# A change to a kernel

A Trainium2 kernel in raw Bass for eight cores. Each change is traced through the code before it is run; then its result is given, and at the end why.

## The inputs

From the reference program:

~~~python
kernel_name = 'mk_vit_tower_cls_d2_tok_img768_r4_a4e19a'
~~~

The reference program's inputs, by name, type and shape, before any split over the cores:

~~~text
x: float32 [16, 3, 128, 128]
cls_tok: float32 [1, 1, 192]
L0_tok_ln1_g: float32 [768]
L0_tok_ln1_b: float32 [768]
L0_tok_W: float32 [768, 192]
L0_tok_b: float32 [192]
L0_tok_ln2_g: float32 [192]
L0_tok_ln2_b: float32 [192]
L0_attn_Wq: float32 [192, 192]
L0_attn_Wk: float32 [192, 192]
L0_attn_Wv: float32 [192, 192]
L0_attn_Wo: float32 [192, 192]
L0_ffn_attn_q: float32 [4, 192, 768]
L0_ffn_attn_k: float32 [4, 192, 768]
L0_ffn_attn_v: float32 [4, 192, 768]
L0_ffn_attn_o: float32 [4, 768, 192]
L0_ffn_ffn_wi: float32 [4, 192, 768]
L0_ffn_ffn_wo: float32 [4, 768, 192]
L0_ffn_ln1: float32 [4, 192]
L0_ffn_ln2: float32 [4, 192]
L0_ffn_ln_f: float32 [192]
L0_ffn_rel_emb: float32 [32, 12]
L0_ffn_gate_w: float32 [2, 192, 8]
L0_ffn_moe_w1: float32 [2, 8, 192, 768]
L0_ffn_moe_w2: float32 [2, 8, 768, 192]
L1_attn_sc_token: float32 [1, 196, 192]
L1_attn_W_qkv: float32 [192, 576]
L1_attn_W_proj: float32 [192, 192]
L1_attn_b_proj: float32 [192]
L1_ffn_w_fc_sh: float32 [192, 192]
L1_ffn_w_proj_sh: float32 [192, 192]
L1_ffn_w1: float32 [8, 192, 192]
L1_ffn_w2: float32 [8, 192, 192]
L1_ffn_router_w: float32 [8, 192]
L1_ffn_balance_bias: float32 [8]
~~~

## The kernel

This version passes the check below. Parts that the changes do not touch are left out, as marked.

~~~python
import numpy as np
import concourse.bass as bass
from concourse import mybir
from contextlib import ExitStack
F32 = mybir.dt.float32
U32 = mybir.dt.uint32
ALU = mybir.AluOpType
ACT = mybir.ActivationFunctionType
AX = mybir.AxisListType
CORES = 8
ALL_IMAGES, SIDE, PATCH, COLORS = 16, 8, 16, 3
IMAGES = ALL_IMAGES // CORES
NP = SIDE * SIDE
N = NP + 1
T = IMAGES * N
D, D0, D1 = 192, 128, 64
PIX = PATCH * PATCH * COLORS
PJ = PIX // 128
HEADS, DH, DK = 12, 16, 64
HP = 32
HG = 128 // HP
NG = HEADS // HG
F, FC = 768, 6
FH = FC // 2
HB = HEADS // 2
LAYERS, E = 4, 8
EPS5, EPS6 = 1e-5, 1e-6
MOE_LAYERS = (1, 3)
SC = 196
SCH = SC // 2
KEYS = SC + N
KT = 3
NBUCKETS, MAX_DISTANCE = 32, 128
BK = 128 // NBUCKETS
BGROUPS = -(-N // BK)
BSPLIT = (0, (BGROUPS + 1) // 2, BGROUPS)
W = PJ * D
RING = 20
WARM_UP = 11
VEC = {}
# ... lines 41 to 46 left out
NVEC = _at
ENTRIES = [("tok", W), ("a_qv", 3 * D * 2), ("a_k", 2 * HP * HEADS), ("a_o", 2 * D)]
# ... lines 49 to 56 left out
OUTS = {name: k for k, name in enumerate(["a", *(f"{_m}{_l}" for _l in range(LAYERS) for _m in "of"), "b", "r"])}
ENTRY = {name: k for k, (name, _) in enumerate(ENTRIES)}
def bucket_one_hot():
    rel = np.arange(N - 1, -N, -1)
    nb, exact = NBUCKETS // 2, NBUCKETS // 4
    n = np.abs(rel)
    scale = np.float32(np.log(MAX_DISTANCE / exact))
    large = exact + (np.log(np.maximum(n, 1).astype(np.float32) / np.float32(exact)) / scale
                     * np.float32(nb - exact)).astype(np.int32)
    bucket = (rel > 0) * nb + np.where(n < exact, n, np.minimum(large, nb - 1))
    hot = (np.arange(NBUCKETS)[:, None] == bucket[None, :]).astype(np.float32)
    return np.concatenate([np.pad(hot, ((0, 0), (b, 0)))[:, :2 * N - 1] for b in range(BK)], 0)
def constants():
    p = np.arange(128)
    ident = p[:, None] == p[None, :]
    halves = p[:, None] % D1 == p[None, :] % D1
    causal = np.where(np.arange(N)[None, :] >= p[:, None], 1.0, 0.5)
    return np.concatenate([ident, halves, causal], 1).astype(np.float32)
def spreads():
    sel = np.zeros((E, E + E // 2, 128), np.float32)
    for e in range(E):
        sel[e, e] = 1
        sel[e, E + e // 2, e % 2 * D1:e % 2 * D1 + D1] = 1
    return sel.reshape(E, -1)
class Count:
    def __init__(self, sem, per, start=0):
        self.sem, self.per, self.start = sem, per, start
    def at(self, step, n):
        return self.start + step * self.per + n
def wait(eng, c, step, n):
    if c.at(step, n) > 0:
        eng.wait_ge(c.sem, c.at(step, n))
def vit_tower(nc, a, out):
    ctx = ExitStack()
    with ctx:
        def sb(name, shape, dt=F32):
            return ctx.enter_context(nc.sbuf_tensor(name, shape, dt))
        def sem(name):
            return ctx.enter_context(nc.semaphore(name))
        def count(name, per=1, start=0):
            return Count(sem(name), per, start)
# ... lines 98 to 139 left out
        def part(p, *shape):
            n = int(np.prod(shape))
            x = big[0:p, cut[0]:cut[0] + n]
            cut[0] += n
            assert cut[0] <= big.shape[1], cut
            names = "abcd"[:len(shape)]
            return x.rearrange(f"p ({' '.join(names)}) -> p {' '.join(names)}",
                               **dict(zip(names, shape))) if len(shape) > 1 else x
        P = part(N, 2, IMAGES, HB * N)
        PT = part(128, 2, IMAGES, HB * N)
# ... lines 150 to 153 left out
        X = part(128, PIX)
        Xn = part(128, PIX)
        Xt = part(128, PJ, 128)
        yn = part(128, D0 + 2 * D1)
        cut[0] = 0
        aP = part(128, IMAGES, NG, HG * N)
# ... lines 160 to 177 left out
        bank = ctx.enter_context(nc.psum_tensor("bank", [128, 8, 512], F32))
        def vecs(name, k=0, n=1):
            return vec[:, VEC[name][0] + k:VEC[name][0] + k + n]
        s_w = [sem(f"s_w{k}") for k in range(RING)]
# ... lines 182 to 187 left out
        c_sel = sem("c_sel")
        c_v = sem("c_v")
        c_mem = sem("c_mem")
        c_eps = sem("c_eps")
        c_cls = sem("c_cls")
        t_bias = sem("t_bias")
        t_bev = sem("t_bev")
# ... lines 195 to 271 left out
        def over(x, n):
            return x.unsqueeze(1).broadcast_to([x.shape[0], n, x.shape[1]])
        def chunks(x, n):
            return x[:, 0:n * T].rearrange("p (j t) -> p j t", j=n)
        UNITS = [(h, i) for h in range(2) for i in range(IMAGES)]
        NORMALISE_AFTER = {2: (0, 1, 2), 3: (3,)}
        BU = HB * IMAGES
        DVE_UNITS = (BU - 1,)
        AHEAD = 3
        SPREAD_BANKS = (6, 7, 2, 3)
        GROUPS = [(i, g) for i in range(IMAGES) for g in range(NG)]
        def last_use(k):
# ... lines 284 to 294 left out
            if name[:2] == "wf":
                layer = int(name[2])
                if layer in MOE_LAYERS:
                    return f_dn.sem, f_dn.at(MOE_LAYERS.index(layer), 1)
                return y_0.sem, y_0.at(OUTS[f"f{layer}"], 1)
            if name[0] == "w" and name[2] == "_":
                m, e = MOE_LAYERS.index(int(name[3])), int(name[5])
                if name[1] == "1":
                    return e_up.sem, e_up.at(m, 2 * e + 2)
# ... lines 304 to 308 left out
        def unit_and_sums(u):
            i, s = divmod(u, HB)
            return bP[:, i, 2 * s:2 * s + 2, 0:KEYS], sm[:, i, 2 * s:2 * s + 2].unsqueeze(2).broadcast_to([N, 2, KEYS])
        def undivided(u):
            return 2 * (u % HB) % HG < 2
        def transposed_bank(u):
            return 6 if u < BU - AHEAD else 2 * (u % AHEAD)
        def own_head(u, x):
            i, s = divmod(u, HB)
            h = 2 * s + x
            r = slice(h % HG * HP, (h % HG + 1) * HP)
            return yT[r, h // HG, i * N:(i + 1) * N], bank[r, 7, x * N:(x + 1) * N]
        block = ctx.enter_context(nc.Block())
        @block.sync
        def _(sp):
# ... lines 324 to 335 left out
            sp.wait_ge(r_res, 1)
            sp.dma_start(out[0:D0, :], hT[:, 0, :]).then_inc(s_out, 16)
            sp.wait_ge(r_res, 2)
            sp.dma_start(out[D0:D, :], hT[0:D1, 1, :]).then_inc(s_out, 16)
            sp.wait_ge(s_out, 32)
        NVECS = 32
        DENSE = 3
        def slot(e):
            return 2 * (e // 2 % 2) + e % 2
        def loaded(eng, name):
            k = ENTRY[name]
            eng.wait_ge(s_w[k % RING], 16 * (k // RING + 1))
            return ring[:, k % RING, :]
        @block.gpsimd
        def _(pool):
            for x, value in ((eps5, EPS5), (eps6, EPS6), (eps56, EPS5 * EPS6)):
                pool.memset(x[:, :], value).then_inc(c_eps, 1)
            pool.memset(ones[:, :], 1.0).then_inc(c_mem, 1)
            pool.memset(kz[:, :, :, :], 0.0).then_inc(c_mem, 1)
            pool.memset(v[:, :, :], 0.0).then_inc(c_v, 1)
            pool.wait_ge(c_v, 1)
            pool.memset(vp[:, :, :, DH:DH + 1], 1.0).then_inc(c_mem, 1)
            pool.iota(iot[:, :, :], [[0, IMAGES], [1, E]], base=0, channel_multiplier=0,
                      allow_small_or_imprecise_dtypes=True).then_inc(c_mem, 1)
            pool.memset(cwT[:, :], 0.0).then_inc(c_sel, 1)
            pool.memset(cw_wide[:, :, :], 0.0).then_inc(c_sel, 1)
            pool.memset(sel[:, :], 0.0).then_inc(c_sel, 1)
            pool.wait_ge(s_vec, NVECS)
            for c in range(2):
                pool.tensor_copy(hT[:, c, 0:T:N], vecs("cls", c).broadcast_to([128, IMAGES])).then_inc(c_cls, 1)
            pool.wait_ge(t_y, 1)
            pool.memset(aP[:, :, :, :], 0.0).then_inc(c_v, 1)
            def times_gain(gain, layer):
                for c in range(2):
                    pool.tensor_scalar(ug_next[:, c, :], uT[:, c, :], vecs(gain, 2 * layer + c), None,
                                       ALU.mult).then_inc(n_next.sem, 1)
            for layer in range(LAYERS):
                if layer == 0:
                    pool.wait_ge(a_s, NG * IMAGES)
                    pool.memset(kz[:, :, :, :], 0.0).then_inc(c_mem, 1)
                    wait(pool, y_0, OUTS["a"], 1)
                    pool.memset(PT[:, :, :, :], 0.0).then_inc(c_v, 1)
                if layer:
                    wait(pool, n_u, layer - 1, 4)
                else:
                    wait(pool, l_done, 1, 1)
                times_gain("t5_ln2", layer)
                def by_head(u, x, op):
                    h, i = UNITS[u]
                    p = P[:, h, i, :].rearrange("p (h k) -> p h k", h=HB)
                    return pool.tensor_tensor(p, p, x[:, i, h * HB:(h + 1) * HB].unsqueeze(2).broadcast_to([N, HB, N]), op)
                for u, (h, i) in enumerate(UNITS):
# ... lines 388 to 394 left out
                if layer + 1 < LAYERS:
                    wait(pool, n_u, layer, 2)
                    times_gain("t5_ln1", layer + 1)
                if layer in MOE_LAYERS:
                    m = MOE_LAYERS.index(layer)
                    for e in range(E):
                        wait(pool, g_bev, m, e // 3 + 1)
# ... lines 402 to 420 left out
        def _(act):
            act.dma_start(X[:, 0:PIX // 2], a["patches"][:, 0:PIX // 2]).then_inc(s_x[0], 16)
            steps = [0]
            def inverse_root(dst, src, eps, signal, scale=1.0):
                steps[0] += 1
                act.activation(dst, src, ACT.Ln, bias=eps[:, :], scale=scale).then_inc(a_step, 1)
                act.wait_ge(a_step, steps[0])
                act.activation(dst, dst, ACT.Exp, scale=-0.5).then_inc(signal.sem, 1)
# ... lines 429 to 433 left out
            for j in range(3):
                act.activation(Xt[:, j, :], bank[:, 0, j * 128:(j + 1) * 128], ACT.Identity,
                               scale=vecs("ln1_g", j), bias=vecs("ln1_b", j)).then_inc(t_xa, 1)
            wait(act, t_var, 1, 1)
            inverse_root(rs[:, :], mv[:, 1:2], eps5, t_rs)
            act.wait_ge(t_yt, 1)
            act.activation(hT[:, 0, :].rearrange("p (i n) -> p i n", n=N)[:, :, 1:N],
                           bank[:, 3, 0:128].rearrange("p (i n) -> p i n", n=NP), ACT.Identity,
                           scale=vecs("ln2_g"), bias=vecs("ln2_b")).then_inc(t_ha, 1)
            for s in range(2):
                act.wait_ge(t_bias, s + 1)
# ... lines 445 to 447 left out
            def ln_block(k):
                for c in range(2):
                    wait(act, l_xc, k, c + 1)
                    act.activation(sq[:, c, :], xc[:, c, :], ACT.Square).then_inc(l_sq.sem, 1)
                wait(act, l_var, k, 1)
                if k == 1:
                    inverse_root(rstd[:, :], bank[:, 7, 0:T], eps56, n_rs, scale=1.0 + EPS6)
                inverse_root(ln_rstd[:, :], bank[:, 7, 0:T], eps5, l_rs)
            def own_blocks(a0, a1, src, signal):
                for h in range(a0, a1):
                    r = slice(h * HP, (h + 1) * HP)
                    act.activation(qz[r, :, :, h * N:(h + 1) * N],
                                   src[r, 0:NG * T].rearrange("p (g i n) -> p g i n", g=NG, i=IMAGES),
                                   ACT.Copy).then_inc(signal, 1)
# ... lines 462 to 473 left out
            def t5_norm(layer, which):
                for c in range(2):
                    wait(act, n_u, *((layer, 1 + c) if which else (layer - 1, 3 + c)))
                    act.activation(sq[:, c, :], uT[:, c, :], ACT.Square).then_inc(n_sq.sem, 1)
                wait(act, n_ms, layer, which + 1)
                inverse_root(rstd[:, :], bank[:, 6 if which else 7, 0:T], eps6, n_rs)
            def exp(layer, u):
                h, i = UNITS[u]
                if i == 0:
                    wait(act, p_sub, layer, h + 1)
                    act.activation(P[:, h, i, :], P[:, h, i, :], ACT.Exp).then_inc(p_exp.sem, 1)
                    return
                wait(act, p_max, layer, u + 1)
                for x in range(HB):
                    k, p = h * HB + x, P[:, h, i, x * N:(x + 1) * N]
                    last = act.activation(p, p, ACT.Exp, bias=mx[:, i, k:k + 1])
                last.then_inc(p_exp.sem, 1)
            for layer in range(LAYERS):
# ... lines 492 to 504 left out
                def transposed(u):
                    h, i = UNITS[u]
                    wait(act, pt_full, layer, u + 1)
                    act.activation(PT[0:N, h, i, :], bank[0:N, 4 + u, 0:HB * N], ACT.Copy).then_inc(pt_act.sem, 1)
# ... lines 509 to 514 left out
                def contexts(u):
                    h, i = UNITS[u]
                    wait(act, c_full, layer, u + 1)
                    act.activation(cT[0:DK, h * FH:(h + 1) * FH, i * N:(i + 1) * N],
                                   bank[0:DK, u, 0:FH * 2 * N].rearrange("p (j n) -> p j n", j=FH)[:, :, 0:N],
                                   ACT.Copy).then_inc(c_act.sem, 1)
# ... lines 521 to 523 left out
                t5_norm(layer, 1)
                if layer in MOE_LAYERS:
                    m = MOE_LAYERS.index(layer)
                    wait(act, g_sub, m, 1)
                    act.activation(gw[:, :, 1:2], gw[:, :, 0:1], ACT.Exp).then_inc(g_exp.sem, 1)
                    def spread_weights(k):
                        n = min(3, E - 3 * k)
                        wait(act, g_bc, m, k + 1)
                        act.activation(cwb[:, 3 * k:3 * k + n, :], chunks(bank[:, 6 + k % 2], n), ACT.Copy).then_inc(g_bev.sem, 1)
# ... lines 533 to 555 left out
            def exps(u):
                i, s = divmod(u, HB)
                act.wait_ge(b_mx, u + 1)
                for k in range(2):
                    h = 2 * s + k
                    last = act.activation(bP[:, i, h, 0:KEYS], bank[0:N, 2 * (u % AHEAD) + k, 0:KEYS], ACT.Exp,
                                          scale=rq[:, i:i + 1] if undivided(u) else 1.0, bias=mx[:, i, h:h + 1], accum_out=sm[:, i, h:h + 1])
                last.then_inc(b_ex, 1)
# ... lines 564 to 589 left out
        def _(dve):
            steps = [0]
            def step(ins):
                steps[0] += 1
                ins.then_inc(v_step, 1)
                dve.wait_ge(v_step, steps[0])
# ... lines 596 to 608 left out
            for j in range(3, PJ):
                dve.tensor_scalar(Xt[:, j, :], bank[:, 1, (j - 3) * 128:(j - 2) * 128], vecs("ln1_g", j), vecs("ln1_b", j),
                                  ALU.mult, ALU.add).then_inc(t_xd, 1)
            dve.wait_ge(t_y, 1)
# ... lines 613 to 615 left out
            wait(dve, t_rs, 1, 1)
            for c0, c1, n in ((0, 0, D), (D, D0, D1)):
                dve.tensor_scalar(yn[:, c0:c0 + n], yt[:, c1:c1 + n], mv[:, 0:1], rs[:, :],
                                  ALU.subtract, ALU.mult).then_inc(t_yn, 1)
            dve.wait_ge(t_yt, 1)
            dve.tensor_scalar(hT[:, 1, :].rearrange("p (i n) -> p i n", n=N)[:, :, 1:N],
                              bank[:, 4, 0:128].rearrange("p (i n) -> p i n", n=NP), vecs("ln2_g", 1), vecs("ln2_b", 1),
                              ALU.mult, ALU.add).then_inc(t_hd, 1)
            def divided(layer, which, signal):
                wait(dve, n_rs, layer, 1 + which)
                wait(dve, n_ug, layer, 2 + 2 * which)
                for c in range(2):
                    dve.tensor_tensor(xn[:, c, :], ug[:, c, :], rstd[:, :], ALU.mult).then_inc(signal.sem, 1)
            def ln_block(k, meanwhile=None):
                wait(dve, l_mean, k, 1)
                for c in range(2):
                    dve.tensor_tensor(xc[:, c, :], hT[:, c, :], bank[:, 6, 0:T], ALU.subtract).then_inc(l_xc.sem, 1)
                if meanwhile:
                    meanwhile()
                if k == 1:
                    wait(dve, l_xc, k, 2)
                    for c in range(2):
                        dve.tensor_scalar(ug[:, c, :], xc[:, c, :], vecs("t5_ln1", c), None, ALU.mult).then_inc(n_ug.sem, 1)
                    divided(0, 0, n_xn)
                wait(dve, l_rs, k, 1)
                dve.tensor_tensor(uT[:, :, :], xc[:, :, :], over(ln_rstd[:, :], 2), ALU.mult).then_inc(l_done.sem, 1)
            def copy_halves(name, b):
                wait(dve, y_half, OUTS[name], 1)
                dve.tensor_copy(half_y[:, :], bank[:, b + 1, 0:T]).then_inc(y_copy.sem, 1)
            dve.wait_ge(t_ha, 1)
            dve.wait_ge(c_cls, 2)
            ln_block(0)
            dve.wait_ge(a_k, 1)
            dve.tensor_tensor(k3, chunks(bank[:, 1], NG), over(ln_rstd[:, :], NG), ALU.mult).then_inc(a_kd, 1)
            dve.wait_ge(c_mem, 3)
            dve.wait_ge(a_q, 1)
            dve.tensor_tensor(q3.rearrange("p (g t) -> p g t", g=NG), chunks(bank[:, 0], NG), over(ln_rstd[:, :], NG),
                              ALU.mult).then_inc(a_qr, 1)
            dve.wait_ge(a_qr, 1)
            for h in range(1, HG):
                r = slice(h * HP, (h + 1) * HP)
                dve.tensor_copy(qz[r, :, :, h * N:(h + 1) * N],
                                q3[r].rearrange("p (g i n) -> p g i n", g=NG, i=IMAGES)).then_inc(a_qd, 1)
            dve.wait_ge(a_v, 1)
            dve.tensor_copy(vp[:, :, :, 0:DH], bank[0:N, 2, 0:IMAGES * D].rearrange("p (i h d) -> p i h d", i=IMAGES, h=HEADS)
                            ).then_inc(a_vd, 1)
            for u, (i, g) in enumerate(GROUPS):
                dve.wait_ge(a_sqr, u + 1)
                p = aP[0:N, i, g, :].rearrange("p (h q) -> p h q", h=HG)
                dve.scalar_tensor_tensor(p, p, 1.0, over(causal, HG), ALU.add, ALU.mult).then_inc(a_p, 1)
            for i in range(IMAGES):
                dve.wait_ge(a_y, i + 1)
# ... lines 668 to 671 left out
            dve.wait_ge(a_yt, 1)
            dve.tensor_copy(ayT[0:D1, 1, :], bank[0:D1, 4, 0:T]).then_inc(a_y1, 1)
            copy_halves("a", 5)
            for c in range(2):
# ... lines 676 to 679 left out
            def residual(layer, which, c, src):
                n = 2 * which + c + 1
                if which == 0 or layer + 1 < LAYERS:
                    wait(dve, n_next, layer, n)
                    gain = vecs("t5_ln1", 2 * (layer + 1) + c) if which else vecs("t5_ln2", 2 * layer + c)
                    dve.scalar_tensor_tensor(ug[:, c, :], src, gain, ug_next[:, c, :], ALU.mult, ALU.add).then_inc(n_ug.sem, 1)
                dve.tensor_tensor(uT[:, c, :], uT[:, c, :], src, ALU.add).then_inc(n_u.sem, 1)
            def biased(layer, u):
                h, i = UNITS[u]
                wait(dve, s_full, layer, u + 1)
                dve.tensor_tensor(P[:, h, i, :], bank[0:N, 4 + u, 0:HB * N],
                                  bias[:, h * HB:(h + 1) * HB, :].rearrange("p h k -> p (h k)"), ALU.add).then_inc(p_add.sem, 1)
            def largest(layer, u):
                h, i = UNITS[u]
                wait(dve, p_add, layer, u + 1)
                dve.tensor_reduce(mx[:, i, h * HB:(h + 1) * HB], P[:, h, i, :].rearrange("p (h k) -> p h k", h=HB), AX.X, ALU.max,
                                  negate=True).then_inc(p_max.sem, 1)
            def inverse(layer, u):
                h, i = UNITS[u]
                wait(dve, p_exp, layer, u + 1)
                s = sm[:, i, h * HB:(h + 1) * HB]
                step(dve.reduce_sum(s, P[:, h, i, :].rearrange("p (h k) -> p h k", h=HB), AX.X))
                dve.reciprocal(s, s).then_inc(p_inv.sem, 1)
            def best_two(src, found=None):
                for i in range(IMAGES):
                    last = dve.max(top[:, i, :], src[:, i, :])
                step(last)
                if found:
                    found()
                for i in range(IMAGES):
                    last = dve.max_index(idx[:, i, :], top[:, i, :], src[:, i, :])
                step(last)
                step(dve.tensor_copy(idf[:, :, :], idx[:, :, :]))
            def one_hot(i, place, then, op, dst):
                if place:
                    return dve.tensor_scalar(dst[:, i, :], iot[:, i, :], idf[:, i, 1:2], then, ALU.is_equal, op)
                return dve.scalar_tensor_tensor(dst[:, i, :], iot[:, i, :], idf[:, i, 0:1], then, ALU.is_equal, op)
            dve.wait_ge(t_bev, 2)
            for layer in range(LAYERS):
# ... lines 719 to 734 left out
                def transposed(u):
                    h, i = UNITS[u]
                    wait(dve, pt_full, layer, u + 1)
                    dve.tensor_copy(PT[0:N, h, i, :], bank[0:N, 4 + u, 0:HB * N]).then_inc(pt_dve.sem, 1)
# ... lines 739 to 747 left out
                for c in range(2):
                    wait(dve, (y_0, y_1)[c], OUTS[f"o{layer}"], 1)
                    residual(layer, 0, c, bank[:, 4 + c, 0:T])
                moe = layer in MOE_LAYERS
                if moe:
                    m = MOE_LAYERS.index(layer)
                    divided(layer, 1, g_xn)
                wait(dve, n_rs, layer, 2)
# ... lines 756 to 788 left out
            for c in range(2):
                dve.scalar_tensor_tensor(hT[:, c, :], xn[:, c, :], vecs("ln_f", c), hT[:, c, :], ALU.mult, ALU.add).then_inc(f_res, 1)
            dve.wait_ge(c_mem, 7)
            dve.wait_ge(f_res, 2)
            def shared_values():
                dve.wait_ge(b_sc, 3)
                dve.tensor_copy(vsp[:, :, :, 0:DH], bank[0:SCH, 2, 0:2 * D].rearrange("p (j h d) -> p j h d", j=2, h=HEADS)
                                ).then_inc(b_scd, 1)
            ln_block(2, shared_values)
            dve.wait_ge(b_qkv, 1)
            def by_token(r):
                x = ln_rstd[r, :].rearrange("p (i n) -> p i n", i=IMAGES).unsqueeze(1)
                return x.broadcast_to([x.shape[0], NG, IMAGES, N])
# ... lines 802 to 812 left out
            def largest(u):
                i, s = divmod(u, HB)
                dve.wait_ge(b_s, u + 1)
                b0 = 2 * (u % AHEAD)
                m = mx[:, i, 2 * s:2 * s + 2]
                last = dve.tensor_reduce(m, bank[0:N, b0:b0 + 2, 0:KEYS], AX.X, ALU.max, negate=True)
                if undivided(u):
                    step(last)
                    dve.wait_ge(b_rq, 1)
                    last = dve.tensor_scalar(m, m, rq[:, i:i + 1], None, ALU.mult)
                last.then_inc(b_mx, 1)
            def inverse(u):
                i, s = divmod(u, HB)
                dve.wait_ge(b_ex, u + 1)
                x = sm[:, i, 2 * s:2 * s + 2]
                dve.reciprocal(x, x).then_inc(b_inv, 1)
                if u in DVE_UNITS:
                    dve.wait_ge(b_inv, u + 1)
                    p, x = unit_and_sums(u)
                    dve.tensor_tensor(p, p, x, ALU.mult).then_inc(b_nrmd, 1)
# ... lines 833 to 845 left out
            for c in range(2):
                wait(dve, (y_0, y_1)[c], OUTS["b"], 1)
                dve.scalar_tensor_tensor(hT[:, c, :], bank[:, c, 0:T], vecs("b_proj", c), hT[:, c, :],
                                         ALU.add, ALU.add).then_inc(b_res, 1)
            dve.wait_ge(b_res, 2)
            ln_block(3)
            dve.tensor_tensor(rstd[:, :], ln_rstd[:, :], ln_rstd[:, :], ALU.mult).then_inc(r_rs, 1)
            dve.wait_ge(r_sig, 1)
            step(dve.tensor_tensor(cw, lg[:, :, :], over(vecs("balance", 0, E)[0:N], IMAGES), ALU.add))
            def shared_divided():
                dve.wait_ge(r_sqr, 1)
                dve.wait_ge(r_rs, 1)
                dve.tensor_tensor(r2[:, 0, 0:2, :], r2[:, 0, 0:2, :], over(rstd[:, :], 2), ALU.mult).then_inc(r_shared, 1)
# ... lines 859 to 881 left out
        def _(pe):
            def mm(dst, lhs, rhs, start, stop):
                return pe.matmul(dst, lhs, rhs, start=start, stop=stop)
            def both_chunks(dst, w0, w1, x, start=True, stop=True):
                mm(dst, w0, x[:, 0, :], start, False)
                return mm(dst, w1, x[0:D1, 1, :], False, stop)
            def chunk1(b, terms, start=True, stop=True, at=0):
                for j, (w, x) in enumerate(terms):
                    half = (at + j) % 2
                    r = slice(half * D1, (half + 1) * D1)
                    last = mm(bank[r, b + 1, 0:T], w[:, D0:D], x, start and j < 2, stop and j >= len(terms) - 2)
                return last
            def chunk0(b, terms, start=True, stop=True):
                for j, (w, x) in enumerate(terms):
                    last = mm(bank[:, b, 0:T], w[:, 0:D0], x, start and j == 0, stop and j == len(terms) - 1)
                return last
            def add_halves(name, b):
                wait(pe, y_copy, OUTS[name], 1)
                mm(bank[:, b + 1, 0:T], halves, half_y[:, :], True, True).then_inc(y_1.sem, 1)
            def rest(name, b, terms):
                half = len(terms) // 2
                chunk1(b, terms[half:], start=False, at=half).then_inc(y_half.sem, 1)
                chunk0(b, terms[half:], start=False).then_inc(y_0.sem, 1)
                add_halves(name, b)
            def back(name, b, terms):
                chunk1(b, terms).then_inc(y_half.sem, 1)
                chunk0(b, terms).then_inc(y_0.sem, 1)
                add_halves(name, b)
            def blocks(w, x, n):
                return [(w[:, j * D:(j + 1) * D], x[:, j, :]) for j in range(n)]
            def moments(b, x):
                return both_chunks(bank[:, b, 0:T], mean_of[:, :], mean_of[0:D1, :], x)
            def keep_warm(n, b):
                for k in range(n):
                    mm(bank[:, b, 0:128], mean_of[:, :], mean_of[:, :], True, True)
# ... lines 917 to 926 left out
            pe.wait_ge(c_mem, 1)
            mm(bank[:, 2, 0:D], ones[0:1, :], vecs("tok_b", 0, D)[0:1, :], True, False)
            for j in range(PJ):
                if j < 3:
                    pe.wait_ge(t_xa, j + 1)
                else:
                    pe.wait_ge(t_xd, j - 2)
                last = mm(bank[:, 2, 0:D], Xt[:, j, :], w[:, j * D:(j + 1) * D], False, j == PJ - 1)
            last.then_inc(t_y, 1)
            pe.wait_ge(s_bw, 16)
            for s in range(2):
                for g in range(BSPLIT[s], BSPLIT[s + 1]):
                    k = (g - BSPLIT[s]) * BK * HEADS
                    last = mm(bank[0:N, s, k:k + BK * HEADS], bw[:, N - 1 - g * BK:2 * N - 1 - g * BK], bw[:, 2 * N - 1:],
                              True, True)
                last.then_inc(t_bias, 1)
            keep_warm(4, 5)
            pe.wait_ge(t_yn, 2)
            for c in range(2):
                last = pe.transpose(bank[:, 3 + c, 0:128], yn[:, c * 128:(c + 1) * 128], ident)
            last.then_inc(t_yt, 1)
            keep_warm(3, 5)
            def ln_mean(k):
                moments(6, hT).then_inc(l_mean.sem, 1)
            def ln_var(k):
                wait(pe, l_sq, k, 2)
                moments(7, sq).then_inc(l_var.sem, 1)
            pe.wait_ge(c_cls, 2)
            pe.wait_ge(t_ha, 1)
            pe.wait_ge(t_hd, 1)
            ln_mean(0)
            keep_warm(3, 5)
            def heads(b, w, x, norm=None):
                n = HEADS * HP
                for g in range(NG):
                    if g == 1 and norm is not None:
                        ln_var(norm)
                    last = both_chunks(bank[:, b, g * T:(g + 1) * T], w[:, g * 128:(g + 1) * 128],
                                       w[0:D1, n + g * 128:n + (g + 1) * 128], x)
                return last
            def values(b, w):
                for i in range(IMAGES):
                    mm(bank[0:N, b, i * D:(i + 1) * D], uT[:, 0, i * N:(i + 1) * N], w[:, 0:D], True, False)
                    last = mm(bank[0:N, b, i * D:(i + 1) * D], uT[0:D1, 1, i * N:(i + 1) * N], w[0:D1, D:2 * D], False, True)
                return last
            w, wk = loaded(pe, "a_qv"), loaded(pe, "a_k")
            wait(pe, l_xc, 0, 2)
            pe.wait_ge(t_bev, 2)
            heads(1, wk, xc, 0).then_inc(a_k, 1)
# ... lines 976 to 993 left out
            for i in range(IMAGES):
                pe.wait_ge(a_yd, i + 1)
                y = ay[:, i].rearrange("p h d -> p (h d)")
                pe.transpose(bank[:, 3, i * N:(i + 1) * N], y[:, 0:D0], ident[0:N, 0:N])
                last = pe.transpose(bank[0:D1, 4, i * N:(i + 1) * N], y[:, D0:D], ident[0:N, 0:N])
            last.then_inc(a_yt, 1)
            w = loaded(pe, "a_o")
            keep_warm(3, 7)
            pe.wait_ge(a_y0, 1)
            pe.wait_ge(a_y1, 1)
            back("a", 5, [(w[:, 0:D], ayT[:, 0, :]), (w[0:D1, D:2 * D], ayT[0:D1, 1, :])])
            keep_warm(3, 7)
            pe.wait_ge(a_res, 2)
            ln_mean(1)
            keep_warm(5, 7)
            def project0(w, x, b, s):
                for j in range(FH):
                    k = s * FH + j
                    mm(bank[:, b, j * T:(j + 1) * T], w[:, k * 128:(k + 1) * 128], x[:, 0, :], j == 0, False)
            def project1(w, x, b, s):
                r = slice(s * D1, (s + 1) * D1)
                for j in range(FH):
                    last = mm(bank[:, b, j * T:(j + 1) * T], w[r, F + j * 128:F + (j + 1) * 128], x[r, 1, :], False, j == FH - 1)
                return last
            def project(w, x, b, s):
                project0(w, x, b, s)
                return project1(w, x, b, s)
            def project1_both(w, x, b, signal):
                for j in range(FH):
                    for s in range(2):
                        r = slice(s * D1, (s + 1) * D1)
                        last = mm(bank[:, b + s, j * T:(j + 1) * T], w[r, F + j * 128:F + (j + 1) * 128], x[r, 1, :],
                                  False, j == FH - 1)
                        if j == FH - 1:
                            last.then_inc(signal.sem, 1)
            def normed(layer, which, w, full):
                wait(pe, n_ug, layer, 2 * which + 1)
                for s in range(2):
                    project0(w, ug, s, s)
                wait(pe, n_ug, layer, 2 * which + 2)
                if layer or which:
                    wait(pe, n_sq, layer, 2 * which + 2)
                    moments(6 if which else 7, sq).then_inc(n_ms.sem, 1)
                else:
                    ln_var(1)
                project1_both(w, ug, 0, full)
            def transposed(layer, u):
                h, i = UNITS[u]
                wait(pe, p_nrm, layer, u + 1)
                for k in range(HB):
                    last = pe.transpose(bank[0:N, 4 + u, k * N:(k + 1) * N], P[:, h, i, k * N:(k + 1) * N], ident[0:N, 0:N])
                last.then_inc(pt_full.sem, 1)
            def contexts(layer, u):
                h, i = UNITS[u]
                wait(pe, (pt_act, pt_dve)[u % 2], layer, u // 2 + 1)
                wait(pe, (v_dve, v_act)[h], layer, i + 1)
                for j in range(FH):
                    k = (h * FH + j) * 2 * DK
                    last = mm(bank[:, u, j * 2 * N:(j + 1) * 2 * N], v[:, i, k:k + 2 * DK],
                              PT[:, h, i, j * 2 * N:(j + 1) * 2 * N], True, True)
                last.then_inc(c_full.sem, 1)
            for layer in range(LAYERS):
# ... lines 1056 to 1070 left out
                for u, (h, i) in enumerate(UNITS):
                    r, n = slice(h * D1, (h + 1) * D1), slice(i * N, (i + 1) * N)
                    mm(bank[0:N, u, 0:F // 2], xn[:, 0, n], w[:, h * F // 2:(h + 1) * F // 2], True, False)
                    if u == 3:
# ... lines 1075 to 1080 left out
                def both_ev(n):
                    wait(pe, c_act, layer, n)
                    wait(pe, c_dve, layer, n)
                out = blocks(w, cT, FC)
                both_ev(2)
                chunk1(4, out[:FH], stop=False)
                contexts(layer, 3)
                chunk0(4, out[:FH], stop=False)
                both_ev(4)
                rest(f"o{layer}", 4, out)
                normed(layer, 1, loaded(pe, f"wi{layer}"), f_up)
                wf = loaded(pe, f"wf{layer}")
                if layer not in MOE_LAYERS:
                    wait(pe, f_ev, layer, 1)
                    down = blocks(wf, hid[:, 0], FC)
                    chunk1(2, down[:FH], stop=False)
                    chunk0(2, down[:FH], stop=False)
                    wait(pe, f_ev, layer, 2)
                    rest(f"f{layer}", 2, down)
                    continue
                m = MOE_LAYERS.index(layer)
                wait(pe, g_xn, m, 2)
                for i in range(IMAGES):
                    n = slice(i * N, (i + 1) * N)
                    g = vecs("gate", m * 2 * E, 2 * E)
                    mm(bank[0:N, 6, i * E:(i + 1) * E], xn[:, 0, n], g[:, 0:E], True, False)
                    last = mm(bank[0:N, 6, i * E:(i + 1) * E], xn[:, 1, n], g[:, E:2 * E], False, True)
                last.then_inc(g_log.sem, 1)
                def two_up(g):
                    pair = [(e, loaded(pe, f"w1_{layer}_{e}"), (4, 0)[e % 2]) for e in (2 * g, 2 * g + 1)]
                    for e, w, b in pair:
                        if e == 1:
                            wait(pe, f_ev, layer, 2)
                        elif e >= 2:
                            wait(pe, e_act, m, 2 * e - 2)
                        for s in range(2):
                            project0(w, xn, b + s, s)
                    for e, w, b in pair:
                        project1_both(w, xn, b, e_up)
                def two_down(g):
                    pair = [(e, blocks(loaded(pe, f"w2_{layer}_{e}"), hid[:, slot(e)], FC), e == E - 1)
                            for e in (2 * g, 2 * g + 1)]
                    for e, terms, end in pair:
                        wait(pe, e_muld, m, e + 1)
                        wait(pe, e_mulp, m, e + 1)
                        last = chunk1(2, terms, start=False, stop=end)
                        if end:
                            last.then_inc(y_half.sem, 1)
                    for e, terms, end in pair:
                        last = chunk0(2, terms, start=False, stop=end)
                        last.then_inc((y_0 if end else e_dn).sem, 1)
# ... lines 1132 to 1143 left out
                def spread(k):
                    if k == 2:
                        wait(pe, g_bev, m, 1)
                    n = min(3, E - 3 * k)
                    for j in range(n):
                        e = 3 * k + j
                        last = mm(bank[:, 6 + k % 2, j * T:(j + 1) * T], sel[:, e * 128:(e + 1) * 128], cwT[:, :], True, True)
                    last.then_inc(g_bc.sem, 1)
# ... lines 1152 to 1166 left out
            for g in range(NG):
                dst = bank[:, g // 2, g % 2 * SC:(g % 2 + 1) * SC]
                mm(dst, wk[:, g * 128:(g + 1) * 128], sc[:, 0:SC], True, False)
                last = mm(dst, wk[0:D1, n + g * 128:n + (g + 1) * 128], sc[0:D1, SC:2 * SC], False, True)
                if g:
                    last.then_inc(b_sc, 1)
            def shared_values(j):
                dst, s = bank[0:SCH, 2, j * D:(j + 1) * D], slice(j * SCH, (j + 1) * SCH)
                mm(dst, sc[:, 0:SC][:, s], wv[:, 0:D], True, False)
                return mm(dst, sc[0:D1, SC:2 * SC][:, s], wv[0:D1, D:2 * D], False, True)
            shared_values(0)
            pe.wait_ge(f_res, 2)
# ... lines 1179 to 1187 left out
            def b_scores(u):
                i, s = divmod(u, HB)
                if u >= AHEAD:
                    pe.wait_ge(b_ex, u - AHEAD + 1)
                for k in range(2):
                    h = 2 * s + k
                    g, x = divmod(h, HG)
                    last = mm(bank[0:N, 2 * (u % AHEAD) + k, 0:KEYS], qz[:, g, i, x * N:(x + 1) * N], kcat[:, g, i, :], True, True)
                last.then_inc(b_s, 1)
# ... lines 1197 to 1211 left out
            def b_values(u):
                i, s = divmod(u, HB)
                pe.wait_ge(b_pa, u + 1)
                if u >= 2:
                    pe.wait_ge(b_ya, u - 1)
                    pe.wait_ge(b_yd, u - 1)
                half = s % 2 * D1
                f, f1 = s * D1, n + s * D1
                dst = bank[half:half + D1, 7, 0:2 * N]
                for j in range(2):
                    mm(dst, v[0:SCH, j, f1:f1 + D1], bPT[:, u % 2, j, :], j == 0, False)
                mm(dst, v[0:N, i, f:f + D1], bPT[0:N, u % 2, 2, :], False, True).then_inc(b_y, 1)
            pe.wait_ge(b_sca, NG * IMAGES)
            pe.wait_ge(b_scd, 1)
# ... lines 1226 to 1249 left out
            w = loaded(pe, "shared")
            both_chunks(bank[:, 0, 0:T], w[:, 0:D0], w[0:D1, D:D + D0], xc)
            ln_var(3)
            for k in range(2):
                last = both_chunks(bank[k * D1:(k + 1) * D1, 0, T:2 * T], w[:, D0:D], w[0:D1, D + D0:2 * D], xc)
            last.then_inc(r_up, 1)
            rows = [slice(k * D1, (k + 1) * D1) for k in range(2)]
            def hidden(p, k):
                return bank[:, p + 1, k * T:(k + 1) * T], bank[rows[k], p + 1, 2 * T:3 * T]
            def from_chunk1(pairs):
                for last in (False, True):
                    for p, k in pairs:
                        w, (h0, h1) = ring[:, ENTRY[f"pair{p}"] % RING, :], hidden(p, k)
                        if last:
                            mm(h0, w[rows[k], 2 * D:2 * D + D0], xc[rows[k], 1, :], False, k == 1).then_inc((r_row0, r_up)[k], 1)
                        else:
                            mm(h1, w[rows[k], 2 * D + D0:3 * D], xc[rows[k], 1, :], False, False)
            def pair(p):
                w = loaded(pe, f"pair{p}")
                for k in range(2):
                    mm(hidden(p, k)[0], w[:, k * D:k * D + D0], xc[:, 0, :], k == 0, False)
                for k in range(2):
                    mm(hidden(p, k)[1], w[:, k * D + D0:(k + 1) * D], xc[:, 0, :], False, False)
                if p:
                    pe.wait_ge(r_row0, p)
                from_chunk1([(p, 0), (p - 1, 1)] if p else [(p, 0)])
            pair(0)
            wait(pe, l_done, 3, 1)
            for i in range(IMAGES):
                t, g = slice(i * N, (i + 1) * N), vecs("router", 0, 2 * E)
                mm(bank[0:N, 5, i * E:(i + 1) * E], uT[:, 0, t], g[:, 0:E], True, False)
                last = mm(bank[0:N, 5, i * E:(i + 1) * E], uT[0:D1, 1, t], g[0:D1, E:2 * E], False, True)
            last.then_inc(r_log, 1)
            for p in range(1, E // 2):
# ... lines 1284 to 1291 left out
            pe.wait_ge(r_rel, 2)
            pe.wait_ge(r_shared, 1)
            terms = [(w[0:k, j * D:(j + 1) * D], r2[0:k, 0, j, :]) for j, k in ((0, 128), (1, D1))]
            chunk1(0, terms, stop=False)
            chunk0(0, terms, stop=False)
            pe.wait_ge(r_cws, 1)
            for p in range(E // 2):
                if p >= 2:
                    pe.wait_ge(r_rel, p + 1)
                for j, s in enumerate((2 * p, 2 * p + 1, E + p)):
                    last = mm(bank[:, SPREAD_BANKS[p], j * T:(j + 1) * T], sel[:, s * 128:(s + 1) * 128], cwT[:, :], True, True)
                last.then_inc(r_bc, 1)
            for p in range(E // 2):
                pe.wait_ge((r_mulp, r_muld)[p % 2], p // 2 + 1)
                terms, end = blocks(ring[:, ENTRY[f"pair{p}"] % RING, 3 * D:], rc[:, p], 3), p == E // 2 - 1
                last1, last0 = chunk1(0, terms, start=False, stop=end), chunk0(0, terms, start=False, stop=end)
            last1.then_inc(y_half.sem, 1)
            last0.then_inc(y_0.sem, 1)
            add_halves("r", 0)
def _chunked(x):
    return np.concatenate([x[:D0], np.concatenate([x[D0:], x[D0:]], 0)], 1)
def _filled(x):
    return np.concatenate([x[:D0], np.concatenate([x[D0:], np.zeros_like(x[D0:])], 0)], 1)
def _padded(x):
    y = np.zeros((x.shape[0], HEADS, HP), x.dtype)
    y[:, :, :DH] = x.reshape(x.shape[0], HEADS, DH)
    return y.reshape(x.shape[0], HEADS * HP)
def _up(x):
    return np.concatenate([x[:D0], np.concatenate([x[D0:, :F // 2], x[D0:, F // 2:]], 0)], 1)
def _down(x):
    return x.reshape(-1, 128, x.shape[1]).transpose(1, 0, 2).reshape(128, -1)
def _diagonal(x, n):
    r, c = x.shape
    y = np.zeros((n, r, n, c), x.dtype)
    for k in range(n):
        y[k, :, k, :] = x
    return y.reshape(n * r, n * c)
def kernel(**inputs):
    import concourse.bass as _bass
    from concourse.bass_utils import run_bass_kernel_spmd as _run
    x = {n: np.asarray(v) for n, v in inputs.items()}
    matrices = {"tok": _down(x["L0_tok_W"])}
    matrices["a_qv"] = np.concatenate([_chunked(_padded(x["L0_attn_Wq"].T)), _chunked(x["L0_attn_Wv"].T)], 1)
    matrices["a_k"] = _chunked(_padded(x["L0_attn_Wk"].T))
    matrices["a_o"] = _chunked(x["L0_attn_Wo"].T)
    for layer in range(LAYERS):
        for n in ("q", "k", "v"):
# ... lines 1339 to 1341 left out
        matrices[f"wf{layer}"] = _down(x["L0_ffn_ffn_wo"][layer])
    for m, layer in enumerate(MOE_LAYERS):
        for e in range(E):
            matrices[f"w1_{layer}_{e}"] = _up(x["L0_ffn_moe_w1"][m, e])
            matrices[f"w2_{layer}_{e}"] = _down(x["L0_ffn_moe_w2"][m, e])
    qkv = x["L1_attn_W_qkv"]
    matrices["b_sc"] = np.concatenate([_chunked(x["L1_attn_sc_token"][0].T), _chunked(qkv[:, 2 * D:])], 1)
    matrices["b_q"] = _chunked(_padded(qkv[:, :D]))
    matrices["b_k"] = _chunked(_padded(qkv[:, D:2 * D]))
    matrices["b_o"] = _down(_padded(x["L1_attn_W_proj"].T).T)
    up, dn = x["L1_ffn_w_fc_sh"], x["L1_ffn_w_proj_sh"]
    matrices["shared"] = np.concatenate([_chunked(up), _chunked(dn)], 1)
    for p in range(E // 2):
        (u0, u1), (d0, d1) = x["L1_ffn_w1"][2 * p:2 * p + 2], x["L1_ffn_w2"][2 * p:2 * p + 2]
        matrices[f"pair{p}"] = np.concatenate([u0[:D0], u1[:D0], np.concatenate([u0[D0:], u1[D0:]], 0),
                                               d0[:D0], d1[:D0], np.concatenate([d0[D0:], d1[D0:]], 0)], 1)
    weights = np.zeros((len(ENTRIES), 128, W), np.float32)
    for k, (n, m) in enumerate(ENTRIES):
        weights[k, :, :m] = matrices[n]
    columns = {"ln1_g": x["L0_tok_ln1_g"].reshape(PJ, 128).T, "ln1_b": x["L0_tok_ln1_b"].reshape(PJ, 128).T}
    for n, v in (("ln2_g", "L0_tok_ln2_g"), ("ln2_b", "L0_tok_ln2_b"), ("cls", "cls_tok"), ("ln_f", "L0_ffn_ln_f"),
                 ("b_proj", "L1_attn_b_proj")):
        columns[n] = _chunked(x[v].reshape(D, 1))
    for n, v in (("t5_ln1", "L0_ffn_ln1"), ("t5_ln2", "L0_ffn_ln2")):
        columns[n] = np.concatenate([_chunked(r.reshape(D, 1)) for r in x[v]], 1)
    columns["gate"] = np.concatenate([_filled(g) for g in x["L0_ffn_gate_w"]], 1)
    columns["router"] = _chunked(x["L1_ffn_router_w"].T)
    columns["tok_b"] = np.broadcast_to(x["L0_tok_b"], (128, D))
    columns["balance"] = np.broadcast_to(x["L1_ffn_balance_bias"], (128, E))
    arrays = {"weights": weights, "vec": np.concatenate([columns[n] for n in VEC], 1), "consts": constants(), "spreads": spreads(),
              "buckets": np.concatenate([bucket_one_hot(), _diagonal(x["L0_ffn_rel_emb"], BK)], 1)}
    arrays = {n: np.ascontiguousarray(v) for n, v in arrays.items()}
    patches = x["x"].reshape(ALL_IMAGES, COLORS, SIDE, PATCH, SIDE, PATCH).transpose(0, 2, 4, 3, 5, 1)
    patches = np.ascontiguousarray(patches).reshape(CORES, IMAGES * NP, PIX)
    nc = _bass.Bass("TRN2", target_bir_lowering=False)
    a = {n: nc.dram_tensor(f"in_{n}", v.shape, F32, kind="ExternalInput").ap() for n, v in arrays.items()}
    a["patches"] = nc.dram_tensor("in_patches", patches.shape[1:], F32, kind="ExternalInput").ap()
    out = nc.dram_tensor("out_T", (D, T), F32, kind="ExternalOutput").ap()
    vit_tower(nc, a, out)
    shared = {f"in_{n}": v for n, v in arrays.items()}
    r = _run(nc, [{**shared, "in_patches": patches[c]} for c in range(CORES)], core_ids=list(range(CORES)))
    y = np.stack([r.results[c]["out_T"] for c in range(CORES)])
    return np.ascontiguousarray(y.reshape(CORES, D, IMAGES, N).transpose(0, 2, 3, 1)).reshape(ALL_IMAGES, N, D)
~~~

## The check

Each version is built for the chip and then run in the instruction-level simulator with its race detector on. The run must end, and the outputs must be finite and agree with the reference within bounds. A version can fail by a data race, a semaphore race, a deadlock, NaN or inf, wrong values, a read of memory that it has not written, or a refusal by the build. The simulator fills memory that was never written with NaN and refuses most reads of bytes that still belong to an earlier tile. The race detector takes semaphore waits and drains, with what follows from them, as order. Queue order serves between TensorE's matmuls and transposes, except in the row-tile case below; on another engine it does not order a compute instruction's write after an earlier compute instruction's read, whatever the distance. It also counts as data races, when nothing orders them, two engines on one PSUM bank and 32-partition quadrant, reads included; two matmuls from different row tiles of one tiling mode into one bank and quadrant; and two Pool instructions in which different Q7 cores both read or both write the same 16 partitions, the cores being counted from each operand's start partition. A wait on an engine's compute instruction covers its earlier compute instructions. Most reads of SBUF or PSUM bytes last written under another tensor's name are refused, padding included.

## Change 1, to the kernel above

~~~diff
--- before.py
+++ after.py
@@ -363,6 +363,10 @@
             pool.wait_ge(s_vec, NVECS)
             for c in range(2):
                 pool.tensor_copy(hT[:, c, 0:T:N], vecs("cls", c).broadcast_to([128, IMAGES])).then_inc(c_cls, 1)
+            pool.wait_ge(c_cls, 2)
+            gates = vecs("gate", 0, 2 * 2 * E).rearrange("p (m r e) -> p m r e", m=2, r=2)
+            pool.memset(gates[D1:128, :, 1, :], 0.0).then_inc(c_cls, 1)
+            pool.wait_ge(c_cls, 3)
             pool.wait_ge(t_y, 1)
             pool.memset(aP[:, :, :, :], 0.0).then_inc(c_v, 1)
             def times_gain(gain, layer):
@@ -1100,6 +1104,7 @@
                     continue
                 m = MOE_LAYERS.index(layer)
                 wait(pe, g_xn, m, 2)
+                pe.wait_ge(c_cls, 3)
                 for i in range(IMAGES):
                     n = slice(i * N, (i + 1) * N)
                     g = vecs("gate", m * 2 * E, 2 * E)
@@ -1310,8 +1315,6 @@
             add_halves("r", 0)
 def _chunked(x):
     return np.concatenate([x[:D0], np.concatenate([x[D0:], x[D0:]], 0)], 1)
-def _filled(x):
-    return np.concatenate([x[:D0], np.concatenate([x[D0:], np.zeros_like(x[D0:])], 0)], 1)
 def _padded(x):
     y = np.zeros((x.shape[0], HEADS, HP), x.dtype)
     y[:, :, :DH] = x.reshape(x.shape[0], HEADS, DH)
@@ -1364,7 +1367,7 @@
         columns[n] = _chunked(x[v].reshape(D, 1))
     for n, v in (("t5_ln1", "L0_ffn_ln1"), ("t5_ln2", "L0_ffn_ln2")):
         columns[n] = np.concatenate([_chunked(r.reshape(D, 1)) for r in x[v]], 1)
-    columns["gate"] = np.concatenate([_filled(g) for g in x["L0_ffn_gate_w"]], 1)
+    columns["gate"] = np.concatenate([_chunked(g) for g in x["L0_ffn_gate_w"]], 1)
     columns["router"] = _chunked(x["L1_ffn_router_w"].T)
     columns["tok_b"] = np.broadcast_to(x["L0_tok_b"], (128, D))
     columns["balance"] = np.broadcast_to(x["L1_ffn_balance_bias"], (128, E))
~~~

### Trace

1. Hunks in order.
 - Pool stream: adds a wait on `c_cls` 2, a four-dim view `gates` of `vec`'s gate columns, a memset of partitions 64..127 of chunk 1 for both m with a third `c_cls` increment, and a wait on `c_cls` 3.
 - PE stream: adds `pe.wait_ge(c_cls, 3)` before the gate matmuls into bank 6.
 - Host: removes `_filled`.
 - Host: `columns["gate"]` is now built with `_chunked`.

2. Layout. For each of two g of shape [192, 8], `_chunked(g)` is [128, 16]: columns 0..7 are rows 0..127, and columns 8..15 are rows 128..191 twice. Joined, the block is [128, 32]. The view `"p (m r e) -> p m r e"` with m=2, r=2 takes column 16m+8r+e. Thus `gates[D1:128, :, 1, :]` covers columns 8..15 and 24..31 on partitions 64..127. `_filled` put zeros at exactly those places, and nothing else in the block differs between the two host functions.

3. Are the zeros needed, and are they all there? The matmul `xn[:, 1, n]` by `g[:, E:2 * E]` contracts 128 rows, and rows 64..127 of chunk 1 are a duplicate. Without zeros the tail would count twice. For m=0, g[:, 8:16] is columns 8..15; for m=1, the base of 16 gives 24..31. Both are cleared, so the logits equal the old ones.

4. Could the DMA of `vec` land after the memset? `pool.wait_ge(s_vec, NVECS)` stands in front of the cls copies and thus of the memset, with NVECS = 32. The loads themselves are in left-out lines; this same wait already guards Pool's read of `vecs("cls", c)`. The printed constant reads as the full count.

5. Pool against Pool. Operand cores are counted from the start partition, so the memset starting at 64 has core 0 write partitions 64..79, where core 4 wrote in the cls copies and the full-height memsets. The Trainium skill's GPSIMD page says consecutive Pool instructions are no barrier between Q7 cores. Before the memset, `pool.wait_ge(c_cls, 2)` needs both copies (1, then 2), and a wait on the second covers the eps, ones, kz, v, vp, iota, cwT, cw_wide and sel instructions ahead of it. After it, `pool.wait_ge(c_cls, 3)` holds back `pool.memset(aP...)` and all later Pool work. Both sides are fenced.

6. Can the third increment disturb a wait for 2? The waits are `dve.wait_ge(c_cls, 2)`, `pe.wait_ge(c_cls, 2)` and the new Pool one. The value runs 0, 1, 2; the memset is issued only after Pool has seen 2, hence 3 cannot stand in for a copy. A wait for 2 is always met by the same two copies, and the wait for 3 only by the memset. Nothing printed clears `c_cls`.

7. Readers of the written bytes. PE reads the gate columns in layers 1 and 3. At layer 1 `pe.wait_ge(c_cls, 3)` precedes the first matmul; at layer 3 it stands again and is already satisfied. The matmul reads `g` straight from `vec`, so the wait orders the write before the read, and no later write to those bytes is printed. Do ACT or DVE reads of other `vec` columns collide? `ln1_g`, `ln2_g`, `t5_ln1` and the rest are disjoint columns, hence disjoint bytes.

8. Deadlock? Pool's new waits depend only on its own earlier instructions, which need `s_vec`, as before. PE's new wait depends on a memset that Pool issues before its wait for `t_y`. No cycle arises. The memset adds no `c_v` or `c_mem` increment, so `c_mem` 3 and 7 and the `c_v` counts are unchanged.

9. Legality. A memset of fp32 in SBUF over [64, 2, 8] from partition 64, with dim 0 stepping one row and later dims at steps 16 and 1, stays inside the row and is a plain Pool operation. The integer index on a rearranged view is used elsewhere, as in `P[:, h, i, :]`.

10. Is `_filled` still called? The only printed call was the gate column. Part of `kernel` is left out in the q/k/v matrices; no verdict is rested on it. PE bank 6 usage and its guards are unchanged.

11. Weighing: no fault found. The riskiest new access is the Pool memset starting at partition 64 amid full-height Pool writes; `pool.wait_ge(c_cls, 2)` and `pool.wait_ge(c_cls, 3)` close it, and PE's wait for 3 closes the read. The version is expected to pass.

Verdict before the run: it passes the check (chance of passing: 93 in 100).

### Result

The version passed the check. It also gave the right result on a Trainium2 chip.

## Why change 1 passed

A near version failed with a data race:

~~~text
RaceCondition: Serialization hazard (Pool instruction with Q7 core 4 writing SBUF partitions 64-79 then Pool instruction with Q7 core 0 writing SBUF partitions 64-79): the earlier instruction is Pool instruction #15 and engine Pool is only synchronized with Pool instructions through #10 when the current instruction issues; two Q7 cores both reading, or both writing, the same 16 SBUF partitions at the same time can corrupt data and hang the Pool engine (seen on trn2 hardware). Make the Pool engine wait for the earlier instruction's completion before it issues the current one.
Earlier instruction:
[cut]
~~~

From that version to this one:

~~~diff
--- before.py
+++ after.py
@@ -362,8 +362,10 @@
             pool.memset(sel[:, :], 0.0).then_inc(c_sel, 1)
             pool.wait_ge(s_vec, NVECS)
-            for m in range(len(MOE_LAYERS)):
-                pool.memset(vecs("gate", (2 * m + 1) * E, E)[D1:128], 0.0).then_inc(c_cls, 1)
             for c in range(2):
                 pool.tensor_copy(hT[:, c, 0:T:N], vecs("cls", c).broadcast_to([128, IMAGES])).then_inc(c_cls, 1)
+            pool.wait_ge(c_cls, 2)
+            gates = vecs("gate", 0, 2 * 2 * E).rearrange("p (m r e) -> p m r e", m=2, r=2)
+            pool.memset(gates[D1:128, :, 1, :], 0.0).then_inc(c_cls, 1)
+            pool.wait_ge(c_cls, 3)
             pool.wait_ge(t_y, 1)
             pool.memset(aP[:, :, :, :], 0.0).then_inc(c_v, 1)
@@ -646,5 +648,5 @@
                 dve.tensor_copy(half_y[:, :], bank[:, b + 1, 0:T]).then_inc(y_copy.sem, 1)
             dve.wait_ge(t_ha, 1)
-            dve.wait_ge(c_cls, 4)
+            dve.wait_ge(c_cls, 2)
             ln_block(0)
             dve.wait_ge(a_k, 1)
@@ -954,5 +956,5 @@
                 wait(pe, l_sq, k, 2)
                 moments(7, sq).then_inc(l_var.sem, 1)
-            pe.wait_ge(c_cls, 4)
+            pe.wait_ge(c_cls, 2)
             pe.wait_ge(t_ha, 1)
             pe.wait_ge(t_hd, 1)
@@ -1103,4 +1105,5 @@
                 m = MOE_LAYERS.index(layer)
                 wait(pe, g_xn, m, 2)
+                pe.wait_ge(c_cls, 3)
                 for i in range(IMAGES):
                     n = slice(i * N, (i + 1) * N)
~~~

The easiest place to break is `pool.memset(gates[D1:128, :, 1, :], 0.0)`. Its operand starts at partition 64, so Q7 core 0 writes partitions 64-79, which core 4 writes in an instruction that starts at partition 0 and reaches them. The message gives the rule: Pool must wait for the earlier instruction to complete. The GPSIMD page agrees that consecutive Pool instructions are no barrier between cores.

The near version issued its partition-64 memsets before the `hT` copies, and the last wait on Pool's own work ahead of them was `pool.wait_ge(c_v, 1)`, which covers nothing issued after the memset of `v`. Pool was synchronized only through #10 while #15 was the earlier instruction. The message prints core 4 first and core 0 second, so the earlier write starts at partition 0 and the later one at partition 64. The gate memsets are the only writes printed in that stretch of the Pool stream that start at 64, so the later one is a gate memset. The earlier one is a tall instruction issued after the memset of `v`.

Here `pool.wait_ge(c_cls, 2)` waits for both copies and so covers everything Pool issued earlier. `pool.wait_ge(c_cls, 3)` fences the memset from the later `aP` memset, which meets the same partitions with the cores reversed. `pe.wait_ge(c_cls, 3)` orders PE's reads of the gate columns. The cleared columns, 8 to 15 and 24 to 31, are where `_filled` had zeros, so the duplicated rows of `_chunked` add nothing.

The trace in hindsight. The forecast was right. Step 5 decided it: it counted the cores from partition 64 and named the wait on each side of the memset. Steps 2 and 3 settle the values, with the right columns for both m. Step 4 rested partly on the left-out loads of `vec`; the simulator pass supports its reading that the full count of 32 covers them. Step 10 left open another use of `_filled` in the unseen part of `kernel`; since both runs completed, no call that these runs reach remains. The separate chip run gave the right result, so chip correctness does not rest on the simulator alone.

To carry over. When a Pool instruction whose operand starts above partition 0 is added among Pool instructions that start at 0, count the Q7 cores from each start partition and look for a completion wait both before and after it.
